# A change to a kernel

A Trainium2 kernel in Tile. Each change is traced through the code before it is run; then its result is given, and at the end why.

## The inputs

From the reference program:

~~~python
kernel_name = 'mk_decoder_preln_d1_seqx_r4_360aa9'
~~~

The reference program's inputs, by name, type and shape:

~~~text
x: float32 [8, 112, 512]
ctx_2048: float32 [8, 375, 512]
L0_attn_Wqkv_w: float32 [1536, 512]
L0_attn_Wqkv_b: float32 [1536]
L0_xattn_ln_w: float32 [512]
L0_xattn_ln_b: float32 [512]
L0_xattn_wq: float32 [2048, 512]
L0_xattn_wq_scale: float32 []
L0_xattn_q_in_scale: float32 [512]
L0_xattn_wqx: float32 [2048, 512]
L0_xattn_wqx_scale: float32 []
L0_xattn_qx_in_scale: float32 [512]
L0_xattn_wk: float32 [1024, 512]
L0_xattn_wk_scale: float32 []
L0_xattn_k_in_scale: float32 [512]
L0_xattn_wv: float32 [1024, 512]
L0_xattn_wv_scale: float32 []
L0_xattn_v_in_scale: float32 [512]
L0_xattn_w_kv_x: float32 [2048, 512]
L0_xattn_qln_w: float32 [128]
L0_xattn_qln_b: float32 [128]
L0_xattn_kln_w: float32 [128]
L0_xattn_kln_b: float32 [128]
L0_xattn_qxln_w: float32 [128]
L0_xattn_qxln_b: float32 [128]
L0_xattn_kxln_w: float32 [128]
L0_xattn_kxln_b: float32 [128]
L0_xattn_wproj: float32 [512, 4096]
L0_xattn_proj_w_scale: float32 []
L0_xattn_proj_in_scale: float32 []
L0_xattn_proj_smooth: float32 [4096]
L0_ffn_w_gate_up: float32 [4096, 512]
L0_ffn_w_proj: float32 [512, 2048]
~~~

## The kernel

This version passes the check below.

~~~python
from contextlib import ExitStack
import ml_dtypes
import numpy as np
import concourse.bass as bass
import concourse.tile as tile
from concourse import mybir
from concourse._compat import with_exitstack
from concourse.masks import make_causal_mask, make_identity
F32 = mybir.dt.float32
F32R = mybir.dt.float32r
BF = mybir.dt.bfloat16
U16 = mybir.dt.uint16
AF = mybir.ActivationFunctionType
ALU = mybir.AluOpType
AX = mybir.AxisListType
P = 128
B, S, H = 8, 112, 512
HB = B // 2
SH = HB * S
KC = H // P
SC, NJ, CJ = 375, 3, 125
LN_EPS = 1e-5
RMS_EPS = float(2.0**-23)
FF = 2048
CLIP = float(np.float32(ml_dtypes.bfloat16(1e-8)))
ISD = float(P) ** -0.5
V_QKB, V_LNW, V_LNB, V_INS, V_HLN, V_SM, V_SC = 0, 8, 12, 16, 32, 40, 72
NV = 78
@with_exitstack
def decoder_layer(
    ctx: ExitStack,
    tc: tile.TileContext,
    x: bass.AP,
    ctxT: bass.AP,
    vecs: bass.AP,
    vbias: bass.AP,
    rope: bass.AP,
    wqkv: bass.AP,
    wattn: bass.AP,
    wgu: bass.AP,
    wdown: bass.AP,
    out: bass.AP,
):
    nc = tc.nc
    const = ctx.enter_context(tc.tile_pool(name="const", bufs=1))
    xpool = ctx.enter_context(tc.tile_pool(name="x", bufs=1))
    wpool = ctx.enter_context(tc.tile_pool(name="w", bufs=12))
    small = ctx.enter_context(tc.tile_pool(name="small", bufs=6))
    banks8 = ctx.enter_context(ExitStack())
    psum = banks8.enter_context(tc.tile_pool(name="psum", bufs=8, space=bass.MemoryType.PSUM))
    attention = ctx.enter_context(ExitStack())
    hlpool = attention.enter_context(tc.tile_pool(name="hl", bufs=32))
    count = [0]
    def uid(s):
        count[0] += 1
        return f"{s}_{count[0]}"
    def ps(tag="ps", bufs=None):
        return psum.tile([P, 512], F32, tag=tag, name=uid(tag), bufs=bufs)
    def pa():
        return ps("pa", 4)
    def sm(n, dt=F32):
        return small.tile([P, n], dt, tag=f"sm{n}", name=uid("sm"))
    def load_w(src, pool=None, tag="w", bufs=None):
        ws = []
        for k in range(KC):
            w = (pool or wpool).tile([P, 512], F32, tag=tag, name=uid(tag), bufs=bufs)
            nc.sync.dma_start(out=w, in_=src[:, k, :])
            ws.append(w)
        return ws
    xs = []
    for b in range(B):
        t = xpool.tile([S, H], F32, tag=f"x{b}", name=f"x{b}")
        xs.append(t)
    for b in range(HB):
        nc.sync.dma_start(out=xs[b], in_=x[b])
    vec = const.tile([P, NV], F32, tag="vec", name="vec")
    nc.sync.dma_start(out=vec, in_=vecs)
    w_qk = [load_w(wqkv[0]), load_w(wqkv[1])]
    tab = const.tile([P, 4, S], F32, tag="tab", name="tab")
    nc.sync.dma_start(out=tab, in_=rope)
    for b in range(HB, B):
        nc.sync.dma_start(out=xs[b], in_=x[b])
    w_v = load_w(wqkv[2])
    vb = const.tile([S, H], F32, tag="vb", name="vb")
    nc.sync.dma_start(out=vb, in_=vbias.partition_broadcast(S))
    ident = const.tile([P, P], F32, tag="ident", name="ident")
    make_identity(nc, ident)
    mask = const.tile([S, S], F32, tag="mask", name="mask")
    make_causal_mask(nc, mask, -10000.0)
    expo = const.tile([P, 16], F32, tag="expo", name="expo")
    nc.gpsimd.memset(expo, -0.5)
    ones1 = const.tile([P, 1], F32, tag="ones1", name="ones1")
    nc.gpsimd.memset(ones1, 1.0)
    gones = const.tile([P, P], BF, tag="gones", name="gones")
    nc.gpsimd.memset(gones, 0.0)
    nc.gpsimd.memset(gones[0:64, 0:64], 1.0 / 128.0)
    nc.gpsimd.memset(gones[64:128, 64:128], 1.0 / 128.0)
    rins = const.tile([P, 16], F32, tag="rins", name="rins")
    nc.vector.reciprocal(rins, vec[:, V_INS : V_INS + 16])
    rsm = const.tile([P, 32], F32, tag="rsm", name="rsm")
    nc.vector.reciprocal(rsm, vec[:, V_SM : V_SM + 32])
    nc.vector.tensor_scalar_mul(rsm[:, 0:16], rsm[:, 0:16], vec[:, V_SC + 2 : V_SC + 3])
    psc = const.tile([P, 1], F32, tag="psc", name="psc")
    nc.vector.tensor_mul(psc, vec[:, V_SC + 5 : V_SC + 6], vec[:, V_SC + 4 : V_SC + 5])
    epsc = const.tile([P, 4], F32, tag="epsc", name="epsc")
    nc.vector.tensor_mul(epsc, vec[:, V_SC : V_SC + 4], vec[:, V_SC : V_SC + 4])
    nc.vector.reciprocal(epsc, epsc)
    nc.vector.tensor_scalar_mul(epsc, epsc, LN_EPS)
    sgn = const.tile([P, 4], F32, tag="sgn", name="sgn")
    nc.vector.tensor_scalar(sgn, vec[:, V_SC : V_SC + 4], 0.0, 2.0, ALU.is_ge, ALU.mult)
    nc.vector.tensor_scalar_add(sgn, sgn, -1.0)
    hln = const.tile([P, 8], F32, tag="hln", name="hln")
    for i, (sg, f) in enumerate(((0, ISD), (None, ISD), (1, 1.0), (None, 1.0), (3, ISD), (None, ISD), (None, 1.0), (None, 1.0))):
        v = vec[:, V_HLN + i : V_HLN + i + 1]
        if sg is None:
            nc.vector.tensor_scalar_mul(hln[:, i : i + 1], v, f)
        else:
            nc.vector.tensor_scalar(hln[:, i : i + 1], v, sgn[:, sg : sg + 1], f, ALU.mult, ALU.mult)
    def col(i):
        return vec[:, i : i + 1]
    def hcol(i):
        return hln[:, i : i + 1]
    def power(ve, n, rows):
        r = sm(n)
        nc.gpsimd.tensor_tensor(r[:rows], ve[:rows], expo[:rows, :n], ALU.pow)
        return r
    def rsqrt(var, n, rows, eps, scale=None):
        ve = sm(n)
        if scale is None:
            nc.vector.tensor_scalar_add(ve[:rows], var, eps)
        else:
            nc.vector.tensor_scalar(ve[:rows], var, scale, eps, ALU.mult, ALU.add)
        return power(ve, n, rows)
    def layernorm(dst, src):
        st = sm(6)
        nc.vector.bn_stats(st[:S], src)
        mv = sm(2)
        nc.vector.bn_aggr(mv[:S], st[:S])
        r = rsqrt(mv[:S, 1:2], 1, S, LN_EPS)
        nc.vector.tensor_scalar(dst, src, mv[:S, 0:1], r[:S], ALU.subtract, ALU.mult)
    def head_stats(parts, groups):
        rows, n = parts[0].shape[0], len(parts)
        mv = small.tile([P, n, 2], F32, tag=f"mv{n}", name=uid("mv"))
        for i, a in enumerate(parts):
            st = sm(6)
            nc.vector.bn_stats(st[:rows], a)
            nc.vector.bn_aggr(mv[:rows, i, :], st[:rows])
        ve = sm(n)
        at = 0
        for m, eps in groups:
            eps = eps if isinstance(eps, float) else eps[:rows]
            nc.vector.tensor_scalar_add(ve[:rows, at : at + m], mv[:rows, at : at + m, 1], eps)
            at += m
        r = power(ve, n, rows)
        nm = sm(n)
        nc.vector.scalar_tensor_tensor(nm[:rows], mv[:rows, :, 0], -1.0, r[:rows], ALU.mult, ALU.mult)
        return r, nm
    def normalise(dst, src, r, nm, i):
        rows = src.shape[0]
        nc.scalar.activation(
            dst, src, AF.Identity, bias=nm[:rows, i : i + 1], scale=r[:rows, i : i + 1]
        )
    def fp8_round(pool, y16, dst, n, last):
        big = pool.tile([P, n], BF, tag="f8m", name=uid("big"))
        nc.scalar.activation(big, y16, AF.Abs, scale=2.0**20)
        nc.vector.tensor_scalar(y16, y16, 448.0, -448.0, ALU.min, ALU.max)
        nc.vector.tensor_scalar(big, big, 448.0 * 2.0**20, 1.5 * 2.0**14, ALU.min, ALU.max)
        t = pool.tile([P, n], F32, tag="f8t", name=uid("f8t"))
        nc.gpsimd.tensor_tensor(t, y16, big, ALU.add)
        last.tensor_tensor(dst, t, big, ALU.subtract)
    def transposed_half(src, half, sink):
        for k in range(KC):
            tp = ps()
            for i in range(HB):
                nc.tensor.transpose(
                    tp[:, i * S : (i + 1) * S], src[i][:, k * P : (k + 1) * P], ident[:S, :S]
                )
            sink(k, tp[:, :SH])
    raws, split = {}, {}
    def load_step(s, what):
        raws[s, what] = load_w(wattn[s, what])
    def split_chunk(s, what, k):
        w = raws[s, what][k]
        hi = hlpool.tile([P, 512], F32R, tag="hl", name=uid("hi"))
        lo = hlpool.tile([P, 512], F32R, tag="hl", name=uid("lo"))
        if what == 2:
            nc.scalar.copy(hi, w)
            nc.gpsimd.tensor_tensor(lo, w, hi.bitcast(F32), ALU.subtract)
        else:
            if what == 0:
                cuts = [(slice(0, 512), 0 if s < 4 else 3)]
            else:
                cuts = [(slice(0, 256), 1), (slice(256, 512), 2)]
            for cut, m in cuts:
                c = col(V_INS + 4 * m + k)
                nc.scalar.activation(hi[:, cut], w[:, cut], AF.Copy, scale=c)
                nc.vector.scalar_tensor_tensor(
                    lo[:, cut], w[:, cut], c, hi[:, cut].bitcast(F32), ALU.mult, ALU.subtract
                )
        split.setdefault((s, what), []).append((hi, lo))
    HALVES = [(h % 32 + 16) % 32 for h in range(32)]
    with ExitStack() as st:
        a1 = st.enter_context(tc.tile_pool(name="a1", bufs=1))
        a2 = st.enter_context(tc.tile_pool(name="a2", bufs=2))
        hT = a1.tile([P, KC, B * S], F32, tag="hT", name="hT")
        for half in range(2):
            hs = []
            for i in range(HB):
                h = a2.tile([S, H], F32, tag="h", name=uid("h"), bufs=4)
                layernorm(h, xs[half * HB + i])
                hs.append(h)
            cols = slice(half * SH, (half + 1) * SH)
            transposed_half(hs, half, lambda k, tp: nc.scalar.copy(hT[:, k, cols], tp))
        qk = {}
        def project_qk(half, oc):
            pq = ps()
            for k in range(KC):
                nc.tensor.matmul(
                    pq[:, :SH],
                    lhsT=w_qk[oc // 4][k][:, (oc % 4) * P : (oc % 4 + 1) * P],
                    rhs=hT[:, k, half * SH : (half + 1) * SH],
                    start=(k == 0),
                    stop=(k == KC - 1),
                )
            qb = a2.tile([P, HB, S], F32, tag="qb", name=uid("qb"))
            nc.scalar.activation(
                qb.rearrange("p b s -> p (b s)"), pq[:, :SH], AF.Identity, bias=col(V_QKB + oc)
            )
            sw = a2.tile([P, HB, S], F32, tag="sw", name=uid("sw"))
            nc.vector.stream_shuffle(
                sw.rearrange("p b s -> p (b s)"), qb.rearrange("p b s -> p (b s)"), HALVES
            )
            t = 2 * (oc // 4)
            c = tab[:, t : t + 1, :].to_broadcast([P, HB, S])
            s = tab[:, t + 1 : t + 2, :].to_broadcast([P, HB, S])
            d = a1.tile([P, HB, S], F32, tag=f"qk{half}_{oc}", name=f"qk{half}_{oc}")
            nc.gpsimd.tensor_tensor(qb, qb, c, ALU.mult)
            nc.vector.tensor_tensor(sw, sw, s, ALU.mult)
            nc.gpsimd.tensor_tensor(d, qb, sw, ALU.add)
            qk[half, oc] = d
        def scores(b):
            half, i = divmod(b, HB)
            pv = ps()
            for k in range(KC):
                nc.tensor.matmul(
                    pv[:S, :],
                    lhsT=hT[:, k, b * S : (b + 1) * S],
                    rhs=w_v[k],
                    start=(k == 0),
                    stop=(k == KC - 1),
                )
            v = a2.tile([S, 16, 33], F32, tag="v", name=uid("v"))
            nc.gpsimd.memset(v[:, :, 32:33], 1.0)
            nc.vector.tensor_tensor(
                v[:, :, 0:32],
                pv[:S, :].rearrange("p (h d) -> p h d", d=32),
                vb.rearrange("p (h d) -> p h d", d=32),
                ALU.add,
            )
            banks = [ps() for _ in range(4)]
            for oc in range(4):
                for r in range(4):
                    rows = slice(32 * r, 32 * r + 32)
                    nc.tensor.matmul(
                        banks[r][:S, oc * S : (oc + 1) * S],
                        lhsT=qk[half, oc][rows, i, :],
                        rhs=qk[half, 4 + oc][rows, i, :],
                        start=True,
                        stop=True,
                    )
            ps_ = []
            for r in range(4):
                p = a2.tile([S, 4, S], F32, tag="p", name=uid("p"), bufs=6)
                nc.vector.tensor_tensor(
                    p,
                    banks[r][:S, :SH].rearrange("p (h t) -> p h t", t=S),
                    mask.rearrange("p (o t) -> p o t", o=1).to_broadcast([S, 4, S]),
                    ALU.add,
                )
                nm = sm(4)
                nc.vector.tensor_reduce(nm[:S], p, AX.X, ALU.max, negate=True)
                nc.gpsimd.tensor_tensor(
                    p, p, nm[:S].rearrange("p (h o) -> p h o", o=1).to_broadcast([S, 4, S]), ALU.add
                )
                nc.scalar.activation(p, p, AF.Exp)
                ps_.append(p)
            return v, ps_
        def turned(b, v, ps_):
            pts = []
            for r in range(4):
                tp = ps()
                for oc in range(4):
                    nc.tensor.transpose(
                        tp[:S, oc * S : (oc + 1) * S], ps_[r][:, oc, :], ident[:S, :S]
                    )
                pt = a2.tile([S, 4, S], F32, tag="pt", name=uid("pt"), bufs=4)
                src = tp[:S, :SH].rearrange("p (h t) -> p h t", t=S)
                if r % 2:
                    nc.vector.tensor_copy(pt, src)
                else:
                    nc.scalar.copy(pt, src)
                pts.append(pt)
            return v, pts
        def attended(b, v, pts):
            for g in range(2):
                po = ps()
                for j in range(8):
                    h = 8 * g + j
                    nc.tensor.matmul(
                        po[:S, 33 * j : 33 * j + 33],
                        lhsT=pts[h % 4][:, h // 4, :],
                        rhs=v[:, h, :],
                        start=True,
                        stop=True,
                    )
                po3 = po[:S, : 8 * 33].rearrange("p (h d) -> p h d", d=33)
                ri = sm(8)
                ri3 = ri[:S].rearrange("p (h o) -> p h o", o=1)
                nc.vector.reciprocal(ri3, po3[:, :, 32:33])
                o = a2.tile([S, 8, 32], F32, tag="o", name=uid("o"))
                nc.vector.tensor_tensor(
                    o, po3[:, :, 0:32], ri3.to_broadcast([S, 8, 32]), ALU.mult
                )
                xg = xs[b][:, g * 256 : (g + 1) * 256]
                nc.gpsimd.tensor_tensor(xg, xg, o.rearrange("p h d -> p (h d)"), ALU.add)
        for half in range(2):
            for oc in (0, 4, 1, 5, 2, 6, 3, 7):
                project_qk(half, oc)
        load_step(0, 0)
        load_step(0, 1)
        wait = None
        for b in range(B + 1):
            if 3 <= b < 7:
                split_chunk(0, 0, b - 3)
                split_chunk(0, 1, b - 3)
            elif b == 7:
                load_step(0, 2)
            pts = turned(b - 1, *wait) if wait else None
            wait = scores(b) if b < B else None
            if pts:
                attended(b - 1, *pts)
    with ExitStack() as outer:
        q1 = outer.enter_context(tc.tile_pool(name="q1", bufs=1))
        w2 = outer.enter_context(tc.tile_pool(name="w2", bufs=2))
        xqx16 = q1.tile([P, KC, B * S], BF, tag="xqx16", name="xqx16")
        def both(out_, lhsT, parts, cut, first, last):
            for i, part in enumerate(parts):
                nc.tensor.matmul(
                    out_, lhsT=lhsT, rhs=part[:, cut], start=first and i == 0, stop=last and i == 1
                )
        def project_out(s, b, cq):
            po = ps()
            for j in range(4):
                both(po[:S, :], cq[:, j * S : (j + 1) * S], split[s, 2][j], slice(0, 512), j == 0, j == 3)
            nc.vector.scalar_tensor_tensor(xs[b], po[:S, :], psc[:S], xs[b], ALU.mult, ALU.add)
        def quantised(po, head):
            y = w2.tile([P, 4, S], BF, tag="f8y", name=uid("y"))
            nc.vector.tensor_tensor(
                y,
                po[:, :SH].rearrange("p (h s) -> p h s", s=S),
                rsm[:, head : head + 4].rearrange("p (h o) -> p h o", o=1).to_broadcast([P, 4, S]),
                ALU.mult,
            )
            cq = w2.tile([P, SH], F32R, tag="cq", name=uid("cq"))
            fp8_round(w2, y.rearrange("p h s -> p (h s)"), cq, SH, nc.gpsimd)
            return cq
        def project_q(s, b, xq):
            pq = pa()
            for k in range(KC):
                both(
                    pq[:S, :], xq[:, k, b * S : (b + 1) * S], split[s, 0][k], slice(0, 512),
                    k == 0, k == KC - 1,
                )
            return pq
        def turn_q(q, ln, pool):
            tp = ps()
            for j in range(4):
                nc.tensor.transpose(
                    tp[:, j * S : (j + 1) * S], q[:, j * P : (j + 1) * P], ident[:S, :S]
                )
            qT = pool.tile([P, SH], F32, tag="qT", name=uid("qT"))
            nc.scalar.activation(qT, tp[:, :SH], AF.Identity, bias=hcol(ln + 1), scale=hcol(ln))
            return qT
        def run(first, stages, extra, early):
            project, normed, turn, score, weigh, turn_p, attend = stages
            items = [(first + c, b) for c in range(4) for b in range(B)]
            n = len(items)
            at = {}
            for i in range(n + 3):
                if i < n:
                    s, b = items[i]
                    extra(s, b)
                    at[i] = project(s, b)
                if 0 <= i - 3 < n:
                    project_out(*items[i - 3], at.pop(i - 3))
                if 0 <= i - 2 < n:
                    t2 = turn_p(at[i - 2])
                if 0 <= i - 1 < n:
                    t = turn(at[i - 1])
                if i < n and early:
                    at[i] = normed(at[i])
                if 0 <= i - 2 < n:
                    at[i - 2] = quantised(attend(t2), 4 * items[i - 2][0])
                if 0 <= i - 1 < n:
                    at[i - 1] = weigh(score(t))
                if i < n and not early:
                    at[i] = normed(at[i])
        with ExitStack() as st:
            s1 = st.enter_context(tc.tile_pool(name="s1", bufs=1))
            xq = [s1.tile([P, KC, B * S], F32R, tag=f"xq{m}", name=f"xq{m}") for m in range(3)]
            with ExitStack() as st0:
                s0 = st0.enter_context(tc.tile_pool(name="s0", bufs=2))
                for half in range(2):
                    hs = []
                    for i in range(HB):
                        h = s0.tile([S, H], F32, tag="h", name=uid("h"), bufs=4)
                        layernorm(h, xs[half * HB + i])
                        layernorm(h, h)
                        hs.append(h)
                    cols = slice(half * SH, (half + 1) * SH)
                    def quantise(k, tp):
                        ln = s0.tile([P, SH], F32, tag="ln", name=uid("ln"))
                        nc.vector.tensor_scalar(
                            ln, tp, col(V_LNW + k), col(V_LNB + k), ALU.mult, ALU.add
                        )
                        for m in range(4):
                            y = s0.tile([P, SH], BF, tag="y", name=uid("y"), bufs=4)
                            nc.scalar.activation(
                                y, ln, AF.Copy, scale=rins[:, 4 * m + k : 4 * m + k + 1]
                            )
                            dst = (xq[m] if m < 3 else xqx16)[:, k, cols]
                            fp8_round(s0, y, dst, SH, nc.vector)
                    transposed_half(hs, half, quantise)
            s2 = st.enter_context(tc.tile_pool(name="s2", bufs=2))
            banks8.close()
            psum = outer.enter_context(tc.tile_pool(name="psum4", bufs=4, space=bass.MemoryType.PSUM))
            def project(s, b):
                pq = project_q(s, b, xq[0])
                pkv = pa()
                for m in range(2):
                    for k in range(KC):
                        both(
                            pkv[:S, m * 256 : (m + 1) * 256],
                            xq[1 + m][:, k, b * S : (b + 1) * S],
                            split[s, 1][k],
                            slice(m * 256, (m + 1) * 256),
                            k == 0,
                            k == KC - 1,
                        )
                r, nm = head_stats(
                    [pq[:S, j * P : (j + 1) * P] for j in range(4)]
                    + [pkv[:S, j * P : (j + 1) * P] for j in range(2)],
                    [(4, epsc[:, 0:1]), (2, epsc[:, 1:2])],
                )
                return pq, pkv, r, nm
            def normed(a):
                pq, pkv, r, nm = a
                q = s2.tile([S, 512], F32, tag="q", name=uid("q"))
                kk = s2.tile([S, 256], F32, tag="k", name=uid("k"))
                v = s2.tile([S, 256], F32, tag="v", name=uid("v"), bufs=3)
                for j in range(4):
                    normalise(q[:, j * P : (j + 1) * P], pq[:S, j * P : (j + 1) * P], r, nm, j)
                for j in range(2):
                    normalise(kk[:, j * P : (j + 1) * P], pkv[:S, j * P : (j + 1) * P], r, nm, 4 + j)
                nc.scalar.copy(v, pkv[:S, 256:512])
                return q, kk, v
            def turn(a):
                q, kk, v = a
                qT = turn_q(q, 0, s2)
                tp = ps()
                for j in range(2):
                    nc.tensor.transpose(
                        tp[:, j * S : (j + 1) * S], kk[:, j * P : (j + 1) * P], ident[:S, :S]
                    )
                kT = s2.tile([P, 2 * S], F32, tag="kT", name=uid("kT"))
                nc.vector.tensor_scalar(kT, tp[:, : 2 * S], hcol(2), hcol(3), ALU.mult, ALU.add)
                return qT, kT, v
            def score(a):
                qT, kT, v = a
                pp = ps()
                for j in range(4):
                    nc.tensor.matmul(
                        pp[:S, j * S : (j + 1) * S],
                        lhsT=qT[:, j * S : (j + 1) * S],
                        rhs=kT[:, (j // 2) * S : (j // 2 + 1) * S],
                        start=True,
                        stop=True,
                    )
                nm = sm(4)
                nc.vector.tensor_reduce(
                    nm[:S], pp[:S, :SH].rearrange("p (h t) -> p h t", t=S), AX.X, ALU.max, negate=True
                )
                p = s2.tile([S, 4, S], F32, tag="p", name=uid("p"))
                sums = sm(4)
                for j in range(4):
                    nc.scalar.activation(
                        p[:, j, :], pp[:S, j * S : (j + 1) * S], AF.Exp,
                        bias=nm[:S, j : j + 1], accum_out=sums[:S, j : j + 1],
                    )
                return p, sums, v
            def weigh(a):
                p, sums, v = a
                ri = sm(4)
                nc.vector.reciprocal(ri[:S], sums[:S])
                bc = ri[:S].rearrange("p (h o) -> p h o", o=1).to_broadcast([S, 4, p.shape[2]])
                nc.gpsimd.tensor_tensor(p, p, bc, ALU.mult)
                return p, v
            def turn_p(a):
                p, v = a
                tp = ps()
                for j in range(4):
                    nc.tensor.transpose(tp[:S, j * S : (j + 1) * S], p[:, j, :], ident[:S, :S])
                pT = s2.tile([S, SH], F32, tag="pT", name=uid("pT"))
                nc.scalar.copy(pT, tp[:S, :SH])
                return pT, v
            def attend(a):
                pT, v = a
                po = ps()
                for g in range(2):
                    nc.tensor.matmul(
                        po[:, g * 2 * S : (g + 1) * 2 * S],
                        lhsT=v[:, g * P : (g + 1) * P],
                        rhs=pT[:, g * 2 * S : (g + 1) * 2 * S],
                        start=True,
                        stop=True,
                    )
                return po
            def extra(s, b):
                if b == 0:
                    if s:
                        for k in range(KC):
                            split_chunk(s, 1, k)
                elif b <= 2:
                    if b == 1:
                        load_step(s + 1, 0)
                        if s < 3:
                            load_step(s + 1, 1)
                    for k in range(2 * b - 2, 2 * b):
                        split_chunk(s, 2, k)
                elif b == 3:
                    load_step(s + 1, 2)
                else:
                    split_chunk(s + 1, 0, b - 4)
            run(0, (project, normed, turn, score, weigh, turn_p, attend), extra, False)
        with ExitStack() as st:
            s1 = st.enter_context(tc.tile_pool(name="c1", bufs=1))
            s2 = st.enter_context(tc.tile_pool(name="c2", bufs=2))
            cts, wx = {}, {}
            def load_ct(i):
                t = s1.tile([P, KC, SC], F32, tag="ct", name=uid("ct"), bufs=2)
                nc.sync.dma_start(out=t, in_=ctxT[i % B])
                cts[i] = t
            wx[4] = load_w(wattn[4, 1], s1, "wx", 8)
            load_ct(0)
            xqx = s1.tile([P, KC, B * S], F32R, tag="xqx", name="xqx")
            for b in range(B):
                cols = slice(b * S, (b + 1) * S)
                nc.vector.tensor_copy(xqx[:, :, cols], xqx16[:, :, cols])
            def project(s, b):
                pq = project_q(s, b, xqx)
                ct = cts.pop((s - 4) * B + b)
                pkvs = []
                for j in range(NJ):
                    pkv = pa()
                    for k in range(KC):
                        nc.tensor.matmul(
                            pkv[:CJ, :],
                            lhsT=ct[:, k, j * CJ : (j + 1) * CJ],
                            rhs=wx[s][k],
                            start=(k == 0),
                            stop=(k == KC - 1),
                        )
                    pkvs.append(pkv)
                q = head_stats([pq[:S, j * P : (j + 1) * P] for j in range(4)], [(4, epsc[:, 3:4])])
                kv = head_stats(
                    [pkvs[j][:CJ, g * P : (g + 1) * P] for j in range(NJ) for g in range(2)],
                    [(6, LN_EPS)],
                )
                return pq, pkvs, q, kv
            def normed(a):
                pq, pkvs, qn, kn = a
                q = s2.tile([S, 512], F32, tag="q", name=uid("q"))
                kx = s2.tile([CJ, NJ, 256], F32, tag="k", name=uid("k"), bufs=1)
                vx = s2.tile([CJ, NJ, 256], F32, tag="v", name=uid("v"), bufs=3)
                for j in range(4):
                    normalise(q[:, j * P : (j + 1) * P], pq[:S, j * P : (j + 1) * P], *qn, j)
                for j in range(NJ):
                    for g in range(2):
                        cut = slice(g * P, (g + 1) * P)
                        normalise(kx[:, j, cut], pkvs[j][:CJ, cut], *kn, 2 * j + g)
                    nc.scalar.copy(vx[:, j, :], pkvs[j][:CJ, 256:512])
                return q, kx, vx
            def turn(a):
                q, kx, vx = a
                qT = turn_q(q, 4, s2)
                kT = s2.tile([P, 2, SC], F32, tag="kT", name=uid("kT"))
                for g in range(2):
                    tp = ps()
                    for j in range(NJ):
                        nc.tensor.transpose(
                            tp[:, j * CJ : (j + 1) * CJ],
                            kx[:, j, g * P : (g + 1) * P],
                            ident[:CJ, :CJ],
                        )
                    nc.vector.tensor_scalar(kT[:, g, :], tp[:, :SC], hcol(6), hcol(7), ALU.mult, ALU.add)
                return qT, kT, vx
            def score(a):
                qT, kT, vx = a
                p = s2.tile([S, 4, SC], F32, tag="p", name=uid("p"), bufs=1)
                sums = sm(4)
                for j in range(4):
                    pp = ps()
                    nc.tensor.matmul(
                        pp[:S, :SC],
                        lhsT=qT[:, j * S : (j + 1) * S],
                        rhs=kT[:, j // 2, :],
                        start=True,
                        stop=True,
                    )
                    nm = sm(1)
                    nc.vector.tensor_reduce(nm[:S], pp[:S, :SC], AX.X, ALU.max, negate=True)
                    nc.scalar.activation(
                        p[:, j, :], pp[:S, :SC], AF.Exp, bias=nm[:S], accum_out=sums[:S, j : j + 1]
                    )
                return p, sums, vx
            def turn_p(a):
                p, vx = a
                pT = s2.tile([CJ, NJ, SH], F32, tag="pT", name=uid("pT"), bufs=1)
                for j in range(NJ):
                    tp = ps()
                    for h in range(4):
                        nc.tensor.transpose(
                            tp[:CJ, h * S : (h + 1) * S],
                            p[:, h, j * CJ : (j + 1) * CJ],
                            ident[:S, :S],
                        )
                    nc.scalar.copy(pT[:, j, :], tp[:CJ, :SH])
                return pT, vx
            def attend(a):
                pT, vx = a
                po = ps()
                for g in range(2):
                    for j in range(NJ):
                        nc.tensor.matmul(
                            po[:, g * 2 * S : (g + 1) * 2 * S],
                            lhsT=vx[:, j, g * P : (g + 1) * P],
                            rhs=pT[:, j, g * 2 * S : (g + 1) * 2 * S],
                            start=(j == 0),
                            stop=(j == NJ - 1),
                        )
                return po
            def extra(s, b):
                i = (s - 4) * B + b + 1
                if i < 4 * B:
                    load_ct(i)
                if b <= 2 and b:
                    for k in range(2 * b - 2, 2 * b):
                        split_chunk(s, 2, k)
                if s == 7:
                    return
                if b == 1:
                    load_step(s + 1, 0)
                elif b == 3:
                    load_step(s + 1, 2)
                elif b >= 4:
                    split_chunk(s + 1, 0, b - 4)
                    if b == 4:
                        wx[s + 1] = load_w(wattn[s + 1, 1], s1, "wx", 8)
            run(4, (project, normed, turn, score, weigh, turn_p, attend), extra, True)
    attention.close()
    psum = ctx.enter_context(tc.tile_pool(name="psum8", bufs=8, space=bass.MemoryType.PSUM))
    f1 = ctx.enter_context(tc.tile_pool(name="f1", bufs=1))
    f2 = ctx.enter_context(tc.tile_pool(name="f2", bufs=2))
    NU = FF // 256
    def ternary(w, dst):
        wh = f2.tile([P, 512], BF, tag="tw", name=uid("tw"))
        nc.scalar.activation(wh, w, AF.Copy, scale=0.5)
        aw = f2.tile([P, 512], BF, tag="ta", name=uid("ta"))
        nc.scalar.activation(aw, w, AF.Abs)
        pg = ps()
        nc.tensor.matmul(pg, lhsT=gones, rhs=aw, start=True, stop=True)
        g = f2.tile([P, 512], BF, tag="tg", name=uid("tg"))
        nc.vector.tensor_scalar_max(g, pg, CLIP / 2.0)
        th = f2.tile([P, 512], BF, tag="th", name=uid("th"))
        nc.vector.tensor_tensor(th, g, aw, ALU.is_lt)
        nc.vector.tensor_tensor(th, th, g, ALU.mult)
        nc.vector.scalar_tensor_tensor(
            th.bitcast(U16), wh.bitcast(U16), 0x8000, th.bitcast(U16),
            ALU.bitwise_and, ALU.bitwise_or,
        )
        nc.gpsimd.tensor_tensor(th, th, wh, ALU.subtract)
        nc.gpsimd.tensor_tensor(th, th, wh, ALU.add)
        nc.scalar.activation(dst, th, AF.Copy, scale=2.0)
    order = []
    for u in range(NU):
        order.append(("gu", u))
        if u % 2:
            order.append(("down", u // 2))
    loaded = [0]
    fraws = {}
    def load_next():
        if loaded[0] < len(order):
            what, i = order[loaded[0]]
            loaded[0] += 1
            fraws[what, i] = load_w(wgu[i] if what == "gu" else wdown[i])
    for _ in range(3):
        load_next()
    def weights(what, i):
        d = f2.tile([P, 4, 512], F32R, tag=f"wf_{what}", name=uid("wf"))
        for k, w in enumerate(fraws.pop((what, i))):
            ternary(w, d[:, k, :])
        load_next()
        return d
    def parted(pool, tag, src, dst):
        nc.scalar.copy(dst[0], src)
        nc.vector.tensor_tensor(dst[1], src, dst[0].bitcast(F32), ALU.subtract)
    wg = weights("gu", 0)
    hT = [f1.tile([P, KC, B * S], F32R, tag=f"h3T{m}", name=f"h3T{m}") for m in range(2)]
    for half in range(2):
        hs = []
        for i in range(HB):
            h = f2.tile([S, H], F32, tag="h", name=uid("h"), bufs=4)
            layernorm(h, xs[half * HB + i])
            hs.append(h)
        cols = slice(half * SH, (half + 1) * SH)
        transposed_half(
            hs, half, lambda k, tp: parted(f2, "h", tp, [hT[0][:, k, cols], hT[1][:, k, cols]])
        )
    sq = f1.tile([P, B * S], F32, tag="sq", name="sq")
    ys = [f1.tile([S, H], F32, tag=f"y{b}", name=f"y{b}") for b in range(B)]
    hid = None
    for u in range(NU):
        wcur = wg
        if u % 2 == 0:
            hid = [f2.tile([P, 4, B * S], F32R, tag=f"hid{m}", name=uid("hid")) for m in range(2)]
            wg = weights("gu", u + 1)
        else:
            wd = weights("down", u // 2)
        for blk in range(2):
            for half in range(2):
                cols = slice(half * SH, (half + 1) * SH)
                pair = []
                for m in range(2):
                    pp = ps()
                    for k in range(KC):
                        for part in range(2):
                            nc.tensor.matmul(
                                pp[:, :SH],
                                lhsT=wcur[:, k, m * 256 + blk * P : m * 256 + (blk + 1) * P],
                                rhs=hT[part][:, k, cols],
                                start=(k == 0 and part == 0),
                                stop=(k == KC - 1 and part == 1),
                            )
                    pair.append(pp)
                d = f2.tile([P, SH], F32, tag="sg", name=uid("sg"))
                nc.scalar.activation(d, pair[0][:, :SH], AF.Silu)
                nc.vector.tensor_tensor(d, d, pair[1][:, :SH], ALU.mult)
                parted(f2, "hid", d, [t[:, 2 * (u % 2) + blk, cols] for t in hid])
                if u == 0 and blk == 0:
                    nc.scalar.activation(sq[:, cols], d, AF.Square)
                else:
                    s2_ = f2.tile([P, SH], F32, tag="s2", name=uid("s2"))
                    nc.scalar.activation(s2_, d, AF.Square)
                    nc.gpsimd.tensor_tensor(sq[:, cols], sq[:, cols], s2_, ALU.add)
        if u % 2:
            if u + 1 < NU:
                wg = weights("gu", u + 1)
            last = u == NU - 1
            if last:
                pr = ps()
                for b in range(B):
                    nc.tensor.matmul(
                        pr[:S, b : b + 1],
                        lhsT=sq[:, b * S : (b + 1) * S],
                        rhs=ones1,
                        start=True,
                        stop=True,
                    )
                rstd = rsqrt(pr[:S, 0:B], B, S, RMS_EPS, 1.0 / FF)
            for b in range(B):
                po = ps()
                for k in range(4):
                    for part in range(2):
                        nc.tensor.matmul(
                            po[:S, :],
                            lhsT=hid[part][:, k, b * S : (b + 1) * S],
                            rhs=wd[:, k, :],
                            start=(k == 0 and part == 0),
                            stop=(k == 3 and part == 1),
                        )
                if u == 1:
                    nc.vector.tensor_copy(ys[b], po[:S, :])
                else:
                    nc.vector.tensor_tensor(ys[b], ys[b], po[:S, :], ALU.add)
                if last:
                    nc.vector.scalar_tensor_tensor(
                        ys[b], ys[b], rstd[:S, b : b + 1], xs[b], ALU.mult, ALU.add
                    )
                    nc.sync.dma_start(out=out[b], in_=ys[b])
def kernel(**inputs):
    import concourse.bacc as bacc
    from concourse.bass_utils import run_bass_kernel_spmd
    a = {k: np.asarray(v) for k, v in inputs.items()}
    def X(name):
        return a["L0_xattn_" + name]
    def columns(v):
        return v.reshape(-1, P).T
    def by_input(w):
        return w.reshape(-1, 512, KC, P).transpose(0, 3, 2, 1)
    def by_output(w):
        return w.reshape(512, -1, 4, P).transpose(1, 3, 2, 0)
    def beside(k, v):
        return np.concatenate([k.reshape(-1, 256, 512), v.reshape(-1, 256, 512)], 1).reshape(-1, 512)
    qkvb = a["L0_attn_Wqkv_b"]
    vecs = np.concatenate(
        [columns(qkvb[:1024]), columns(X("ln_w")), columns(X("ln_b"))]
        + [columns(X(n + "_in_scale")) for n in ("q", "k", "v", "qx")]
        + [columns(X(n)) for n in ("qln_w", "qln_b", "kln_w", "kln_b")]
        + [columns(X(n)) for n in ("qxln_w", "qxln_b", "kxln_w", "kxln_b")]
        + [columns(X("proj_smooth"))]
        + [
            np.broadcast_to(X(n).reshape(1, 1), (P, 1))
            for n in ("wq_scale", "wk_scale", "wv_scale", "wqx_scale", "proj_w_scale", "proj_in_scale")
        ],
        axis=1,
    )
    wq, wqx, wp = by_input(X("wq")), by_input(X("wqx")), by_output(X("wproj"))
    kv = by_input(beside(X("wk"), X("wv")))
    kvx = by_input(beside(X("w_kv_x")[:1024], X("w_kv_x")[1024:]))
    wattn = np.concatenate(
        [np.stack([wq, kv, wp[:4]], 1), np.stack([wqx, kvx, wp[4:]], 1)], 0
    )
    gu = a["L0_ffn_w_gate_up"]
    inv = np.float32(1.0) / np.float32(10000.0) ** (np.arange(0, 32, 2, dtype=np.float32) / np.float32(32))
    ang = np.outer(np.arange(S, dtype=np.float32), inv)
    cos, sin = np.cos(ang).T, np.sin(ang).T
    c, s = np.tile(np.concatenate([cos, cos]), (4, 1)), np.tile(np.concatenate([-sin, sin]), (4, 1))
    ks = np.float32(1.0 / np.sqrt(32.0))
    rope = np.stack([c, s, c * ks, s * ks], 1).astype(np.float32)
    arrays = {
        "x": a["x"],
        "ctxT": a["ctx_2048"].reshape(B, SC, KC, P).transpose(0, 3, 2, 1),
        "vecs": vecs,
        "vbias": qkvb[1024:],
        "rope": rope,
        "wqkv": by_input(a["L0_attn_Wqkv_w"]),
        "wattn": wattn,
        "wgu": by_input(beside(gu[:FF], gu[FF:])),
        "wdown": by_output(a["L0_ffn_w_proj"]),
    }
    nc = bacc.Bacc("TRN2", target_bir_lowering=False, num_devices=1)
    sent, args = {}, []
    for name, v in arrays.items():
        v = np.ascontiguousarray(v)
        sent[f"in_{name}"] = v
        args.append(
            nc.dram_tensor(f"in_{name}", v.shape, mybir.dt.from_np(v.dtype), kind="ExternalInput").ap()
        )
    out = nc.dram_tensor("out_0", (B, S, H), F32, kind="ExternalOutput").ap()
    with tile.TileContext(nc) as tc:
        decoder_layer(tc, *args, out)
    return run_bass_kernel_spmd(nc, [sent], core_ids=[0]).results[0]["out_0"]
~~~

## The check

Each version is built for the chip and then run in the instruction-level simulator with its race detector on. The run must end, and the outputs must be finite and agree with the reference within bounds. A version can fail by a data race, a semaphore race, a deadlock, NaN or inf, wrong values, a read of memory that it has not written, or a refusal by the build. The simulator fills memory that was never written with NaN and refuses most reads of bytes that still belong to an earlier tile. Tile gives a tile its slot at its first write; tiles of one tag take their slots in the order in which the code first writes them, while other ready work may be reordered; a deadlock over slots is found when the kernel is built. The race detector takes semaphore waits and drains, with what follows from them, as order. Queue order serves between TensorE's matmuls and transposes, except in the row-tile case below; on another engine it does not order a compute instruction's write after an earlier compute instruction's read, whatever the distance. It also counts as data races, when nothing orders them, two engines on one PSUM bank and 32-partition quadrant, reads included; two matmuls from different row tiles of one tiling mode into one bank and quadrant; and two Pool instructions in which different Q7 cores both read or both write the same 16 partitions, the cores being counted from each operand's start partition. A wait on an engine's compute instruction covers its earlier compute instructions. Most reads of SBUF or PSUM bytes last written under another tensor's name are refused, padding included.

## Change 1, to the kernel above

~~~diff
--- before.py
+++ after.py
@@ -44,12 +44,15 @@
     nc = tc.nc
     const = ctx.enter_context(tc.tile_pool(name="const", bufs=1))
     xpool = ctx.enter_context(tc.tile_pool(name="x", bufs=1))
-    wpool = ctx.enter_context(tc.tile_pool(name="w", bufs=12))
     small = ctx.enter_context(tc.tile_pool(name="small", bufs=6))
     banks8 = ctx.enter_context(ExitStack())
     psum = banks8.enter_context(tc.tile_pool(name="psum", bufs=8, space=bass.MemoryType.PSUM))
     attention = ctx.enter_context(ExitStack())
-    hlpool = attention.enter_context(tc.tile_pool(name="hl", bufs=32))
+    wpool = attention.enter_context(tc.tile_pool(name="w", bufs=12))
+    hlpool = attention.enter_context(tc.tile_pool(name="hl", bufs=24))
+    own = attention.enter_context(ExitStack())
+    hlkv = own.enter_context(tc.tile_pool(name="hlkv", bufs=12, side="right"))
+    dram = ctx.enter_context(tc.tile_pool(name="dram", bufs=1, space=bass.MemoryType.DRAM))
     count = [0]
     def uid(s):
         count[0] += 1
@@ -181,8 +184,9 @@
         raws[s, what] = load_w(wattn[s, what])
     def split_chunk(s, what, k):
         w = raws[s, what][k]
-        hi = hlpool.tile([P, 512], F32R, tag="hl", name=uid("hi"))
-        lo = hlpool.tile([P, 512], F32R, tag="hl", name=uid("lo"))
+        pool = hlkv if what == 1 else hlpool
+        hi = pool.tile([P, 512], F32R, tag="hl", name=uid("hi"))
+        lo = pool.tile([P, 512], F32R, tag="hl", name=uid("lo"))
         if what == 2:
             nc.scalar.copy(hi, w)
             nc.gpsimd.tensor_tensor(lo, w, hi.bitcast(F32), ALU.subtract)
@@ -198,6 +202,45 @@
                     lo[:, cut], w[:, cut], c, hi[:, cut].bitcast(F32), ALU.mult, ALU.subtract
                 )
         split.setdefault((s, what), []).append((hi, lo))
+    NU = FF // 256
+    done, chunks = {}, []
+    for u in range(NU):
+        for name in [("gu", u)] + ([("down", u // 2)] if u % 2 else []):
+            done[name] = dram.tile([P, 4, 512], BF, tag=f"{name[0]}{name[1]}", name=uid("done"))
+            chunks += [(name, k) for k in range(4)]
+    tpool, tern = [], {}
+    def tern_load(c):
+        (what, i), k = chunks[c]
+        w = tpool[0].tile([P, 512], F32, tag="tr", name=uid("tr"), bufs=4)
+        nc.sync.dma_start(out=w, in_=(wgu if what == "gu" else wdown)[i, :, k, :])
+        tern[c] = w
+    def tern_in(c):
+        w = tern.pop(c)
+        wh = tpool[0].tile([P, 512], BF, tag="tw", name=uid("tw"), bufs=4)
+        nc.scalar.activation(wh, w, AF.Copy, scale=0.5)
+        aw = tpool[0].tile([P, 512], BF, tag="ta", name=uid("ta"), bufs=3)
+        nc.scalar.activation(aw, w, AF.Abs)
+        tern[c] = wh, aw
+    def tern_mid(c):
+        wh, aw = tern.pop(c)
+        pg = ps()
+        nc.tensor.matmul(pg, lhsT=gones, rhs=aw, start=True, stop=True)
+        g = tpool[0].tile([P, 512], BF, tag="tg", name=uid("tg"), bufs=2)
+        nc.vector.tensor_scalar_max(g, pg, CLIP / 2.0)
+        th = tpool[0].tile([P, 512], BF, tag="th", name=uid("th"), bufs=3)
+        nc.vector.tensor_tensor(th, g, aw, ALU.is_lt)
+        nc.vector.tensor_tensor(th, th, g, ALU.mult)
+        nc.vector.scalar_tensor_tensor(
+            th.bitcast(U16), wh.bitcast(U16), 0x8000, th.bitcast(U16),
+            ALU.bitwise_and, ALU.bitwise_or,
+        )
+        tern[c] = wh, th
+    def tern_out(c):
+        wh, th = tern.pop(c)
+        nc.gpsimd.tensor_tensor(th, th, wh, ALU.subtract)
+        nc.gpsimd.tensor_tensor(th, th, wh, ALU.add)
+        name, k = chunks[c]
+        nc.sync.dma_start(out=done[name][:, k, :], in_=th)
     HALVES = [(h % 32 + 16) % 32 for h in range(32)]
     with ExitStack() as st:
         a1 = st.enter_context(tc.tile_pool(name="a1", bufs=1))
@@ -381,7 +424,7 @@
             qT = pool.tile([P, SH], F32, tag="qT", name=uid("qT"))
             nc.scalar.activation(qT, tp[:, :SH], AF.Identity, bias=hcol(ln + 1), scale=hcol(ln))
             return qT
-        def run(first, stages, extra, early):
+        def run(first, stages, extra, early, after=None):
             project, normed, turn, score, weigh, turn_p, attend = stages
             items = [(first + c, b) for c in range(4) for b in range(B)]
             n = len(items)
@@ -405,6 +448,8 @@
                     at[i - 1] = weigh(score(t))
                 if i < n and not early:
                     at[i] = normed(at[i])
+                if after:
+                    after(i)
         with ExitStack() as st:
             s1 = st.enter_context(tc.tile_pool(name="s1", bufs=1))
             xq = [s1.tile([P, KC, B * S], F32R, tag=f"xq{m}", name=f"xq{m}") for m in range(3)]
@@ -528,7 +573,7 @@
             def extra(s, b):
                 if b == 0:
                     if s:
-                        for k in range(KC):
+                        for k in range(2, KC):
                             split_chunk(s, 1, k)
                 elif b <= 2:
                     if b == 1:
@@ -541,10 +586,15 @@
                     load_step(s + 1, 2)
                 else:
                     split_chunk(s + 1, 0, b - 4)
+                    if b == 7 and s < 3:
+                        for k in range(2):
+                            split_chunk(s + 1, 1, k)
             run(0, (project, normed, turn, score, weigh, turn_p, attend), extra, False)
+        own.close()
         with ExitStack() as st:
             s1 = st.enter_context(tc.tile_pool(name="c1", bufs=1))
             s2 = st.enter_context(tc.tile_pool(name="c2", bufs=2))
+            tpool.append(s1)
             cts, wx = {}, {}
             def load_ct(i):
                 t = s1.tile([P, KC, SC], F32, tag="ct", name=uid("ct"), bufs=2)
@@ -552,12 +602,10 @@
                 cts[i] = t
             wx[4] = load_w(wattn[4, 1], s1, "wx", 8)
             load_ct(0)
-            xqx = s1.tile([P, KC, B * S], F32R, tag="xqx", name="xqx")
-            for b in range(B):
-                cols = slice(b * S, (b + 1) * S)
-                nc.vector.tensor_copy(xqx[:, :, cols], xqx16[:, :, cols])
             def project(s, b):
-                pq = project_q(s, b, xqx)
+                xqx = s2.tile([P, KC, S], F32R, tag="xqx", name=uid("xqx"))
+                nc.vector.tensor_copy(xqx, xqx16[:, :, b * S : (b + 1) * S])
+                pq = project_q(s, 0, xqx)
                 ct = cts.pop((s - 4) * B + b)
                 pkvs = []
                 for j in range(NJ):
@@ -666,55 +714,33 @@
                     split_chunk(s + 1, 0, b - 4)
                     if b == 4:
                         wx[s + 1] = load_w(wattn[s + 1, 1], s1, "wx", 8)
-            run(4, (project, normed, turn, score, weigh, turn_p, attend), extra, True)
+            def prepare(i):
+                for stage, lag in ((tern_out, 4), (tern_mid, 3), (tern_in, 2), (tern_load, 0)):
+                    at = i - lag
+                    for c in range(3 * at // 2, 3 * (at + 1) // 2):
+                        if 0 <= c < len(chunks):
+                            stage(c)
+            run(4, (project, normed, turn, score, weigh, turn_p, attend), extra, True, prepare)
     attention.close()
     psum = ctx.enter_context(tc.tile_pool(name="psum8", bufs=8, space=bass.MemoryType.PSUM))
     f1 = ctx.enter_context(tc.tile_pool(name="f1", bufs=1))
     f2 = ctx.enter_context(tc.tile_pool(name="f2", bufs=2))
-    NU = FF // 256
-    def ternary(w, dst):
-        wh = f2.tile([P, 512], BF, tag="tw", name=uid("tw"))
-        nc.scalar.activation(wh, w, AF.Copy, scale=0.5)
-        aw = f2.tile([P, 512], BF, tag="ta", name=uid("ta"))
-        nc.scalar.activation(aw, w, AF.Abs)
-        pg = ps()
-        nc.tensor.matmul(pg, lhsT=gones, rhs=aw, start=True, stop=True)
-        g = f2.tile([P, 512], BF, tag="tg", name=uid("tg"))
-        nc.vector.tensor_scalar_max(g, pg, CLIP / 2.0)
-        th = f2.tile([P, 512], BF, tag="th", name=uid("th"))
-        nc.vector.tensor_tensor(th, g, aw, ALU.is_lt)
-        nc.vector.tensor_tensor(th, th, g, ALU.mult)
-        nc.vector.scalar_tensor_tensor(
-            th.bitcast(U16), wh.bitcast(U16), 0x8000, th.bitcast(U16),
-            ALU.bitwise_and, ALU.bitwise_or,
-        )
-        nc.gpsimd.tensor_tensor(th, th, wh, ALU.subtract)
-        nc.gpsimd.tensor_tensor(th, th, wh, ALU.add)
-        nc.scalar.activation(dst, th, AF.Copy, scale=2.0)
-    order = []
-    for u in range(NU):
-        order.append(("gu", u))
-        if u % 2:
-            order.append(("down", u // 2))
-    loaded = [0]
-    fraws = {}
-    def load_next():
-        if loaded[0] < len(order):
-            what, i = order[loaded[0]]
-            loaded[0] += 1
-            fraws[what, i] = load_w(wgu[i] if what == "gu" else wdown[i])
-    for _ in range(3):
-        load_next()
-    def weights(what, i):
-        d = f2.tile([P, 4, 512], F32R, tag=f"wf_{what}", name=uid("wf"))
-        for k, w in enumerate(fraws.pop((what, i))):
-            ternary(w, d[:, k, :])
-        load_next()
-        return d
+    wfs = {}
+    def load_wf(what, i):
+        t = f2.tile([P, 4, 512], BF, tag="wh", name=uid("wh"), bufs=4)
+        nc.sync.dma_start(out=t, in_=done[what, i])
+        d = f2.tile([P, 4, 512], F32R, tag=f"wf_{what}", name=uid("wf"), bufs=3 if what == "gu" else 2)
+        if what == "gu":
+            nc.scalar.activation(d, t, AF.Copy, scale=2.0)
+        else:
+            nc.gpsimd.tensor_scalar_mul(d, t, 2.0)
+        wfs[what, i] = d
     def parted(pool, tag, src, dst):
         nc.scalar.copy(dst[0], src)
         nc.vector.tensor_tensor(dst[1], src, dst[0].bitcast(F32), ALU.subtract)
-    wg = weights("gu", 0)
+    for u in range(3):
+        load_wf("gu", u)
+    load_wf("down", 0)
     hT = [f1.tile([P, KC, B * S], F32R, tag=f"h3T{m}", name=f"h3T{m}") for m in range(2)]
     for half in range(2):
         hs = []
@@ -730,12 +756,13 @@
     ys = [f1.tile([S, H], F32, tag=f"y{b}", name=f"y{b}") for b in range(B)]
     hid = None
     for u in range(NU):
-        wcur = wg
+        wcur = wfs.pop(("gu", u))
         if u % 2 == 0:
             hid = [f2.tile([P, 4, B * S], F32R, tag=f"hid{m}", name=uid("hid")) for m in range(2)]
-            wg = weights("gu", u + 1)
         else:
-            wd = weights("down", u // 2)
+            wd = wfs.pop(("down", u // 2))
+            if u + 1 < NU:
+                load_wf("down", u // 2 + 1)
         for blk in range(2):
             for half in range(2):
                 cols = slice(half * SH, (half + 1) * SH)
@@ -762,9 +789,9 @@
                     s2_ = f2.tile([P, SH], F32, tag="s2", name=uid("s2"))
                     nc.scalar.activation(s2_, d, AF.Square)
                     nc.gpsimd.tensor_tensor(sq[:, cols], sq[:, cols], s2_, ALU.add)
+        if u + 3 < NU:
+            load_wf("gu", u + 3)
         if u % 2:
-            if u + 1 < NU:
-                wg = weights("gu", u + 1)
             last = u == NU - 1
             if last:
                 pr = ps()
~~~

### Trace

1. The diff, hunk by hunk.
 - `wpool` moves into `attention`; `hlpool` goes from 32 to 24 slots; new `hlkv` (12 slots, `side="right"`, closed by `own`); new DRAM pool `dram`.
 - `split_chunk` takes `hlkv` for `what == 1`.
 - `done` (12 DRAM tiles [128,4,512] BF), `chunks`, and the stages `tern_load/in/mid/out` with tags `tr/tw/ta/tg/th`.
 - `run` gains `after(i)`.
 - `extra` of the first run moves two kv chunks to `b == 7` of the previous step; `own.close()` follows that run.
 - `xqx` becomes a per-item [128,4,112] tile.
 - `prepare` drives the four stages in the second run.
 - The FFN drops `ternary`/`weights` for `load_wf`, which reads `done`; tags `wh` (4), `wf_gu` (3), `wf_down` (2).

2. Can 24 `hl` slots block? Step s holds (s,0) with 8 and (s,2) with 8; (s+1,0) at b=4..7 adds 8, making 24. The next eight are (s+1,2) at b=1,2 of s+1; (s,0) was last read by `project(s,7)`, issued before. Then (s+2,0) from b=4 needs (s,2), last read by `project_out` at i-3, which is b=2 of step s+1. Each allocation follows the releasing reads in the code.

3. Can 12 `hlkv` slots block? At b=7 of s, eight tiles of (s,1) are live and four of (s+1,1) are added: 12. The remaining four come at b=0 of s+1, after `project(s,7)`. For s=3 the guard `s < 3` skips. In the first trip, all eight of (0,1) come at attention b=3..6. Chunk order stays 0,1,2,3, so `split[s, 1][k]` indexes properly.

4. Do the raw `w` slots suffice with kv split later? At b=1 of s, (s,2), (s+1,0) and (s+1,1) hold 12; (s,1) chunks 2,3 were split at b=0. At b=3, (s+1,2) takes the slots of (s,2), split at b=1,2. No circular wait follows.

5. Space in the cross phase, bytes per partition: const about 5,800, x 16,384, small about 1,600, w 24,576, hl 49,152, q1 7,168, w2 10,752. c1: `ct` 12,032, `wx` 16,384, ternary tags 8,192+4,096+3,072+2,048+3,072 = 20,480. c2 about 40,960. The sum is about 205,300 against 212,992, the roughly 208 KiB that the Trainium skill's SBUF page gives as usable on trn2. The first run, with `hlkv` at 24,576, comes to about 204,700; the FFN to about 202,400. All leave more than 5 KiB.

6. Is the per-item `xqx` right? `xqx16[:, :, b * S : (b + 1) * S]` is copied and `project_q(s, 0, xqx)` reads columns 0..111. The two slots are released by each item's matmuls. The values equal the old columns.

7. Are the ternary slots enough? `prepare` runs out, mid, in, load in that order. Loads outstanding span two trips: 3 of 4 `tr`. From in to out spans two trips: 3 of 4 `tw`. From mid to out is one trip, at most 2 of 3 `th`; `ta` likewise at most 2 of 3. `pg` uses tag `ps` of `psum4`: four banks beside the four of `pa`, and its only reader `tensor_scalar_max` follows at once.

8. Operand legality of the new lines: `tern_mid` reads `pg` on VectorE, while Pool touches only the SBUF tiles `th`, `wh`, `t`, `d`, so the rule that GpSimd has no PSUM access holds. The DMA out of `th` is BF to BF, with no cast on the sync queue. The factor 2.0, formerly in the last ACTIVATE, is applied in `load_wf`.

9. Who writes every byte of `done` before `load_wf` reads it? `chunks` has 12 names × 4 = 48 entries. Its tail is gu 7 at c=40..43 and down 3 at c=44..47. The only writer is `nc.sync.dma_start(out=done[name][:, k, :], in_=th)` in `tern_out`, called only from `prepare`.
 - The loop is `for i in range(n + 3)` with n = 4 × 8 = 32, so i runs 0..34, and `after(i)` is called once per trip.
 - `tern_out` has lag 4, so `at = i - 4` and c runs over `range(3 * at // 2, 3 * (at + 1) // 2)`.
 - First trips: i=4, at=0, c=0; i=5, at=1, c=1,2.
 - Middle: i=20, at=16, c=24; i=21, at=17, c=25,26.
 - Last: i=34, at=30, 90//2 = 45 to 93//2 = 46, so c=45 only.
 - c=46,47 would need at=31, i=35, a trip that does not exist.

10. Do the other stages finish, and does anything flush the rest? `tern_mid` with lag 3 reaches at=31 at i=34, so c=46,47 are computed into `th` and left in `tern`. After `run(4, ..., prepare)` come `attention.close()` and the FFN pools; no printed line calls `tern_out` again. `done["down", 3][:, 2, :]` and `[:, 3, :]` are therefore never written.

11. Are those bytes read? In the FFN at u=5, `load_wf("down", u // 2 + 1)` is `load_wf("down", 3)`, and `dma_start(out=t, in_=done[what, i])` takes all four k. The DRAM tile has its own tag `down3`, and no other writer exists. Half of what this DMA reads is never-written memory, which the simulator holds as NaN; past that read, `tensor_scalar_mul(d, t, 2.0)` would read it from `t`, and at u=7 `wd[:, 2..3, :]` would enter every `po` and every output.

12. Remaining places. FFN slots: `load_wf("gu", u+3)` comes after the matmuls reading `wf` u, so three slots turn; down alternates two, with down 0 last read at u=1 and down 2 requested at u=3. `own.close()` comes after the last kv read in `project(3,7)`. `wpool` has no use after `attention.close()`.

13. Weighing: slots, space and operands close. The lag of 4 against a loop ending at i=34 leaves two of 48 chunks unstored on every schedule, and a load of them follows. Forecast: the run meets a read of never-written DRAM in down 3. NaN in the outputs would be the consequence of that read, so the read ranks first.

Verdict before the run: it reads memory that it has not written, or goes out of bounds (chance of passing: 3 in 100).

### Result

The version produced NaN or inf.

~~~text
NonfiniteError: done_24_176 has 131072 nan elements, 50%
~~~

## Trying a fix

Step 9, with 10 and 11, found this fault. `done_24_176` is the twenty-fourth `uid`, `("down", 3)`; 131072 of its 262144 elements, the 50% reported, are the missing c=46,47. `prepare(35)` supplies both stores while `s1` is open and keeps every lag.

~~~diff
--- before.py
+++ after.py
@@ -722,4 +722,5 @@
                             stage(c)
             run(4, (project, normed, turn, score, weigh, turn_p, attend), extra, True, prepare)
+            prepare(35)
     attention.close()
     psum = ctx.enter_context(tc.tile_pool(name="psum8", bufs=8, space=bass.MemoryType.PSUM))
~~~

At i=35 `tern_out` gets at=31 and c=46,47, both already in `tern` as `wh, th` pairs. The other stages get c of at least 48 and are guarded off. No tile or slot is added, so the space totals stay. The remaining risk is a race or a value error in the FFN that the NaN stopped from showing; the slot and bank orders there look sound. Chance of passing: 90 in 100.

The patched version passed the check.

The pass confirms that the two missing stores were the fault; the patched version was not run on a chip. The patch cures it: `tern_out` now runs for c=46,47, and nothing of the change is given up. The literal 35 stays tied to `n`, the lag of 4 and the chunk count. Lowering the lags of `tern_out`, `tern_mid` and `tern_in` by one would be another place to mend, by the code's arithmetic.

## Why change 1 failed

The code decides this case: a stage with lag L, driven by a loop whose last trip is i, ends at `at` = i − L, so its last range must reach the end of `chunks`, unless calls after the loop store the rest. Before the change no stage of the ternary weights lagged behind the trips of a loop: `weights` ran `ternary` on all four k of a name before its tile was used. A chip would be harmed too (not run): half of that weight tile would be whatever DRAM held, and it enters every output through `wd`.

The trace in hindsight. Step 9 decided it, by running the loop to its last trip. Step 10 excluded a later flush and step 11 followed the bytes to `load_wf("down", 3)`; these three hold. Step 13 put the read of unwritten DRAM first and NaN as its consequence; the message reports NaN in those very bytes, one and the same fault. The failing version had been built before it ran, so its build had already accepted the slots and the space. The ordering and value questions of steps 2 to 8 and 12 were not settled by the failing run; the patched version shares that code, and its pass agrees with their closing. The trace named no second fault, and none showed.

To carry over. When work is spread as lagged stages over the trips of another loop, compute the last stage's range at the final trip, any calls after the loop included, and compare it with the number of chunks that the consumer later loads.
